# Cross-attention: rescheduling the V projection jobs and their PSUM copy-out within each quad's 32 steps

A Trainium2 kernel in raw Bass, reviewed for correctness before it was run.

## The reference

~~~python
import numpy as np
import jax
import jax.numpy as jnp
def _softmax(x, axis=-1):
    return jax.nn.softmax(x, axis=axis)
def _gelu(x):
    return jax.nn.gelu(x, approximate=True)
def _silu(x):
    return jax.nn.silu(x)
def _sigmoid(x):
    return jax.nn.sigmoid(x)
def _layernorm(x, axis=-1, eps=1e-05):
    m = jnp.mean(x, axis=axis, keepdims=True)
    v = jnp.var(x, axis=axis, keepdims=True)
    return (x - m) / jnp.sqrt(v + eps)
def _scatter_add(tgt, idx, src, axis=0):
    return tgt.at[idx].add(src)
def _segment_sum(src, seg, n):
    return jax.ops.segment_sum(src, seg, n)
kernel_name = 'mk_perceiver_d1_seqx_r4_237093'
def setup_inputs(seed: int=0):
    np.random.seed(seed)
    _w = jnp.asarray
    def _rec_inputs():
        import jax
        import jax.numpy as jnp
        _rk = jax.random.key(seed)
        x = -0.0002928 + 1 * jax.random.normal(jax.random.fold_in(_rk, 1), (4, 256, 256), jnp.float32)
        _lenS = 256 - jax.random.randint(jax.random.fold_in(_rk, 7), (4,), 0, max(1, 256 // 4) + 1, jnp.int32)
        _lenS2 = 4096 - jax.random.randint(jax.random.fold_in(_rk, 8), (4,), 0, max(1, 4096 // 4) + 1, jnp.int32)
        _ctx_768P = jax.random.normal(jax.random.fold_in(_rk, 11), (4, 16, 192), jnp.float32)
        _ctx_768c = jax.random.dirichlet(jax.random.fold_in(_rk, 511), 0.3 * jnp.ones((16,), jnp.float32), (4, 4096))
        _ctx_768t = jnp.einsum('bsk,bkd->bsd', _ctx_768c, _ctx_768P)
        _ctx_768t = _ctx_768t * jax.lax.rsqrt(jnp.mean(jnp.square(_ctx_768t)) + 1e-12) * 0.953939
        ctx_768 = -0.00055796 + 0.999787 * (_ctx_768t + 0.3 * jax.random.normal(jax.random.fold_in(_rk, 611), (4, 4096, 192), jnp.float32))
        return (x, ctx_768)
    x, ctx_768 = _rec_inputs()
    def _L0_xattn_setup():
        import jax, jax.numpy as jnp
        import numpy as np
        HEADS = 16
        DIM_HEAD = 64
        key = jax.random.key(seed)
        ks = jax.random.split(key, 7)
        b, n, m = (2, 512, 256)
        query_dim, context_dim = (256, 192)
        inner = HEADS * DIM_HEAD
        s_q = 1.0 / np.sqrt(query_dim)
        s_c = 1.0 / np.sqrt(context_dim)
        s_i = 1.0 / np.sqrt(inner)
        return {'x': jax.random.normal(ks[0], (b, n, query_dim), jnp.float32), 'context': jax.random.normal(ks[1], (b, m, context_dim), jnp.float32), 'Wq': jax.random.normal(ks[2], (query_dim, inner), jnp.float32) * s_q, 'Wk': jax.random.normal(ks[3], (context_dim, inner), jnp.float32) * s_c, 'Wv': jax.random.normal(ks[4], (context_dim, inner), jnp.float32) * s_c, 'Wo': jax.random.normal(ks[5], (inner, query_dim), jnp.float32) * s_i, 'bo': jax.random.normal(ks[6], (query_dim,), jnp.float32) * 0.01}
    _L0_xattn_all = _L0_xattn_setup()
    _L0_xattn_in = {k: v for k, v in _L0_xattn_all.items() if k in ('Wq', 'Wk', 'Wv', 'Wo', 'bo')}
    del _L0_xattn_all
    def _L0_attn_setup():
        import jax, jax.numpy as jnp
        import numpy as np
        B, T, HS, H, R = (4, 512, 256, 16, 16)
        D = HS // H
        LOGIT_01 = float(np.log(0.1 / 0.9))
        LOGIT_098 = float(np.log(0.98 / 0.02))
        def _rope_cos_sin(seq_len, dim, base=10000.0):
            half = dim // 2
            inv_freq = 1.0 / base ** (jnp.arange(half, dtype=jnp.float32) / half)
            freqs = jnp.arange(seq_len, dtype=jnp.float32)[:, None] * inv_freq[None, :]
            return (jnp.cos(freqs), jnp.sin(freqs))
        def _apply_rope(x, cos, sin):
            c = cos[None, :, None, :]
            s = sin[None, :, None, :]
            x1 = x[..., 0::2]
            x2 = x[..., 1::2]
            r1 = x1 * c - x2 * s
            r2 = x1 * s + x2 * c
            return jnp.stack((r1, r2), axis=-1).reshape(x.shape)
        key = jax.random.key(seed)
        ks = jax.random.split(key, 10)
        def rn(k, shape, s=0.02):
            return jax.random.normal(k, shape, dtype=jnp.float32) * s
        return {'x': jax.random.normal(ks[0], (B, T, HS), dtype=jnp.float32), 'q_w': rn(ks[1], (HS, HS)), 'k_w': rn(ks[2], (HS, HS)), 'v_w': rn(ks[3], (HS, HS)), 'Wq': rn(ks[4], (H, R, D), 0.05), 'Wk': rn(ks[5], (H, R, D), 0.05), 'g_w': rn(ks[6], (H * R, HS)), 'g_b': jnp.full((H * R,), LOGIT_01, dtype=jnp.float32), 'base_decay_logits': jnp.full((H, R), LOGIT_098, dtype=jnp.float32), 'out_w': rn(ks[7], (HS, HS)), 'out_b': jnp.zeros((HS,), dtype=jnp.float32), 'ln_g': jnp.ones((HS,), dtype=jnp.float32), 'ln_b': jnp.zeros((HS,), dtype=jnp.float32)}
    _L0_attn_all = _L0_attn_setup()
    _L0_attn_in = {k: v for k, v in _L0_attn_all.items() if k in ('q_w', 'k_w', 'v_w', 'Wq', 'Wk', 'g_w', 'g_b', 'base_decay_logits', 'out_w', 'out_b', 'ln_g', 'ln_b')}
    del _L0_attn_all
    def _L0_ffn_setup():
        import jax, jax.numpy as jnp
        import numpy as np
        D = 256
        H = 256
        E = 8
        K = 2
        I = 2 * 256
        ROUTE_SCALE = 1.0
        key = jax.random.key(seed)
        ks = jax.random.split(key, 12)
        s = lambda *sh: 1.0 / np.sqrt(sh[-1])
        return {'x': jax.random.normal(ks[0], (1, 512, D), jnp.float32), 'gate_w': jax.random.normal(ks[1], (E, D), jnp.float32) * s(E, D), 'w1': jax.random.normal(ks[2], (E, H, D), jnp.float32) * s(H, D), 'b1': jax.random.normal(ks[3], (E, H), jnp.float32) * 0.01, 'w2': jax.random.normal(ks[4], (E, D, H), jnp.float32) * s(D, H), 'b2': jax.random.normal(ks[5], (E, D), jnp.float32) * 0.01, 'w3': jax.random.normal(ks[6], (E, H, D), jnp.float32) * s(H, D), 'b3': jax.random.normal(ks[7], (E, H), jnp.float32) * 0.01, 'sw1': jax.random.normal(ks[8], (I, D), jnp.float32) * s(I, D), 'sw2': jax.random.normal(ks[9], (I, D), jnp.float32) * s(I, D), 'sw3': jax.random.normal(ks[10], (D, I), jnp.float32) * s(D, I)}
    _L0_ffn_all = _L0_ffn_setup()
    _L0_ffn_in = {k: v for k, v in _L0_ffn_all.items() if k in ('gate_w', 'w1', 'b1', 'w2', 'b2', 'w3', 'b3', 'sw1', 'sw2', 'sw3')}
    del _L0_ffn_all
    return {'x': x, 'ctx_768': ctx_768, 'L0_xattn_Wq': _L0_xattn_in['Wq'], 'L0_xattn_Wk': _L0_xattn_in['Wk'], 'L0_xattn_Wv': _L0_xattn_in['Wv'], 'L0_xattn_Wo': _L0_xattn_in['Wo'], 'L0_xattn_bo': _L0_xattn_in['bo'], 'L0_attn_q_w': _L0_attn_in['q_w'], 'L0_attn_k_w': _L0_attn_in['k_w'], 'L0_attn_v_w': _L0_attn_in['v_w'], 'L0_attn_Wq': _L0_attn_in['Wq'], 'L0_attn_Wk': _L0_attn_in['Wk'], 'L0_attn_g_w': _L0_attn_in['g_w'], 'L0_attn_g_b': _L0_attn_in['g_b'], 'L0_attn_base_decay_logits': _L0_attn_in['base_decay_logits'], 'L0_attn_out_w': _L0_attn_in['out_w'], 'L0_attn_out_b': _L0_attn_in['out_b'], 'L0_attn_ln_g': _L0_attn_in['ln_g'], 'L0_attn_ln_b': _L0_attn_in['ln_b'], 'L0_ffn_gate_w': _L0_ffn_in['gate_w'], 'L0_ffn_w1': _L0_ffn_in['w1'], 'L0_ffn_b1': _L0_ffn_in['b1'], 'L0_ffn_w2': _L0_ffn_in['w2'], 'L0_ffn_b2': _L0_ffn_in['b2'], 'L0_ffn_w3': _L0_ffn_in['w3'], 'L0_ffn_b3': _L0_ffn_in['b3'], 'L0_ffn_sw1': _L0_ffn_in['sw1'], 'L0_ffn_sw2': _L0_ffn_in['sw2'], 'L0_ffn_sw3': _L0_ffn_in['sw3']}
def reference(x, ctx_768, L0_xattn_Wq, L0_xattn_Wk, L0_xattn_Wv, L0_xattn_Wo, L0_xattn_bo, L0_attn_q_w, L0_attn_k_w, L0_attn_v_w, L0_attn_Wq, L0_attn_Wk, L0_attn_g_w, L0_attn_g_b, L0_attn_base_decay_logits, L0_attn_out_w, L0_attn_out_b, L0_attn_ln_g, L0_attn_ln_b, L0_ffn_gate_w, L0_ffn_w1, L0_ffn_b1, L0_ffn_w2, L0_ffn_b2, L0_ffn_w3, L0_ffn_b3, L0_ffn_sw1, L0_ffn_sw2, L0_ffn_sw3):
    import jax
    import jax.numpy as jnp
    def _L0_xattn_ref(x, context, Wq, Wk, Wv, Wo, bo):
        import jax, jax.numpy as jnp
        import numpy as np
        HEADS = 16
        DIM_HEAD = 64
        b, n, _ = x.shape
        h, d = (HEADS, DIM_HEAD)
        scale = d ** (-0.5)
        q = (x @ Wq).reshape(b, n, h, d).transpose(0, 2, 1, 3)
        k = (context @ Wk).reshape(b, -1, h, d).transpose(0, 2, 1, 3)
        v = (context @ Wv).reshape(b, -1, h, d).transpose(0, 2, 1, 3)
        sim = jnp.einsum('bhid,bhjd->bhij', q, k) * scale
        attn = jax.nn.softmax(sim, axis=-1)
        out = jnp.einsum('bhij,bhjd->bhid', attn, v)
        out = out.transpose(0, 2, 1, 3).reshape(b, n, h * d)
        return out @ Wo + bo
    def _L0_attn_ref(x, q_w, k_w, v_w, Wq, Wk, g_w, g_b, base_decay_logits, out_w, out_b, ln_g, ln_b):
        import jax, jax.numpy as jnp
        import numpy as np
        B, T, HS, H, R = (4, 512, 256, 16, 16)
        D = HS // H
        LOGIT_01 = float(np.log(0.1 / 0.9))
        LOGIT_098 = float(np.log(0.98 / 0.02))
        def _rope_cos_sin(seq_len, dim, base=10000.0):
            half = dim // 2
            inv_freq = 1.0 / base ** (jnp.arange(half, dtype=jnp.float32) / half)
            freqs = jnp.arange(seq_len, dtype=jnp.float32)[:, None] * inv_freq[None, :]
            return (jnp.cos(freqs), jnp.sin(freqs))
        def _apply_rope(x, cos, sin):
            c = cos[None, :, None, :]
            s = sin[None, :, None, :]
            x1 = x[..., 0::2]
            x2 = x[..., 1::2]
            r1 = x1 * c - x2 * s
            r2 = x1 * s + x2 * c
            return jnp.stack((r1, r2), axis=-1).reshape(x.shape)
        b, t, hs = x.shape
        h, r, d = Wq.shape
        q = (x @ q_w.T).reshape(b, t, h, d)
        k = (x @ k_w.T).reshape(b, t, h, d)
        v = (x @ v_w.T).reshape(b, t, h, d)
        cos, sin = _rope_cos_sin(t, d)
        q = _apply_rope(q, cos, sin)
        k = _apply_rope(k, cos, sin)
        q_r = jnp.einsum('bthd,hrd->bthr', q, Wq)
        k_r = jnp.einsum('bthd,hrd->bthr', k, Wk)
        g = jax.nn.sigmoid((x @ g_w.T + g_b).reshape(b, t, h, r))
        decay = jax.nn.sigmoid(base_decay_logits)[None, :, :, None]
        scale = 1.0 / jnp.sqrt(jnp.asarray(d, dtype=x.dtype))
        def step(M, inp):
            q_t, k_t, v_t, g_t = inp
            M = M * decay + jnp.einsum('bhr,bhd->bhrd', g_t * k_t * scale, v_t)
            y = jnp.einsum('bhr,bhrd->bhd', q_t, M)
            return (M, y)
        xs = (q_r.transpose(1, 0, 2, 3), k_r.transpose(1, 0, 2, 3), v.transpose(1, 0, 2, 3), g.transpose(1, 0, 2, 3))
        M0 = jnp.zeros((b, h, r, d), dtype=x.dtype)
        _, Y = jax.lax.scan(step, M0, xs)
        Y = Y.transpose(1, 0, 2, 3).reshape(b, t, hs)
        out = Y @ out_w.T + out_b
        hres = x + out
        mu = jnp.mean(hres, axis=-1, keepdims=True)
        var = jnp.mean((hres - mu) ** 2, axis=-1, keepdims=True)
        return (hres - mu) / jnp.sqrt(var + 1e-05) * ln_g + ln_b
    def _L0_ffn_ref(x, gate_w, w1, b1, w2, b2, w3, b3, sw1, sw2, sw3):
        import jax, jax.numpy as jnp
        import numpy as np
        D = 256
        H = 256
        E = 8
        K = 2
        I = 2 * 256
        ROUTE_SCALE = 1.0
        B, S, _ = x.shape
        xt = x.reshape(-1, D)
        logits = xt @ gate_w.T
        scores = jax.nn.softmax(logits.astype(jnp.float32), axis=-1)
        top_vals, idx = jax.lax.top_k(scores, K)
        weights = jnp.take_along_axis(scores, idx, axis=1).astype(x.dtype) * ROUTE_SCALE
        xs = xt[:, None, :] * weights[:, :, None]
        y = jnp.zeros_like(xt)
        for e in range(E):
            mask = (idx == e).astype(x.dtype)
            h = jax.nn.silu(jnp.einsum('tkd,hd->tkh', xs, w1[e]) + b1[e])
            x2 = jnp.einsum('tkh,dh->tkd', h, w2[e]) + b2[e]
            x3 = jnp.einsum('tkd,hd->tkh', xs, w3[e]) + b3[e]
            y = y + jnp.sum(x2 * x3 * mask[:, :, None], axis=1)
        z = jax.nn.silu(xt @ sw1.T) * (xt @ sw2.T) @ sw3.T
        return (y + z).reshape(B, S, D)
    x = x + _L0_xattn_ref(_layernorm(x, axis=-1), ctx_768, L0_xattn_Wq, L0_xattn_Wk, L0_xattn_Wv, L0_xattn_Wo, L0_xattn_bo)
    x = x + _L0_attn_ref(_layernorm(x, axis=-1), L0_attn_q_w, L0_attn_k_w, L0_attn_v_w, L0_attn_Wq, L0_attn_Wk, L0_attn_g_w, L0_attn_g_b, L0_attn_base_decay_logits, L0_attn_out_w, L0_attn_out_b, L0_attn_ln_g, L0_attn_ln_b)
    x = x + _L0_ffn_ref(_layernorm(x, axis=-1), L0_ffn_gate_w, L0_ffn_w1, L0_ffn_b1, L0_ffn_w2, L0_ffn_b2, L0_ffn_w3, L0_ffn_b3, L0_ffn_sw1, L0_ffn_sw2, L0_ffn_sw3)
    return x
_drawn_inputs = setup_inputs
def setup_inputs(seed=0):
    import zlib
    import numpy as np
    out = dict(_drawn_inputs(seed))
    spreads = {'L0_attn_g_b': (-2.1972246170043945, 0.6),
     'L0_attn_base_decay_logits': (3.891820192337036, 0.6),
     'L0_attn_out_b': (0.0, 0.8),
     'L0_attn_ln_g': (1.0, 0.2),
     'L0_attn_ln_b': (0.0, 0.1)}
    factors = {'L0_xattn_bo': 5.811,
     'L0_attn_q_w': 8.0,
     'L0_attn_k_w': 8.0,
     'L0_attn_v_w': 8.0,
     'L0_attn_Wq': 8.0,
     'L0_attn_Wk': 8.0,
     'L0_attn_g_w': 8.0,
     'L0_attn_out_w': 8.0,
     'L0_ffn_b1': 39.162,
     'L0_ffn_b2': 8.0,
     'L0_ffn_b3': 35.411}
    for name, (base, spread) in spreads.items():
        noise = np.random.default_rng([zlib.crc32(name.encode()), seed]).standard_normal(out[name].shape)
        drawn = base * np.exp(spread * noise) if base else spread * noise
        out[name] = jnp.asarray(drawn.astype(out[name].dtype))
    for name, factor in factors.items():
        out[name] = (out[name] * factor).astype(out[name].dtype)
    return out
~~~

## The kernel before

This version passed the check below.

Parts that the change does not touch are left out, as marked.

~~~python
import concourse.bass as bass
from concourse import mybir
from contextlib import ExitStack
F32 = mybir.dt.float32
F32R = mybir.dt.float32r
ALU = mybir.AluOpType
ACT = mybir.ActivationFunctionType
AX = mybir.AxisListType
P = 128
DM = 256
ROWS = 256
RT = ROWS // P
KEYS = 4096
CTX = 192
HEADS = 16
DH = 64
CH = 512
NC = KEYS // CH
KT = CH // P
QH = 4
NG = HEADS // QH
EPS = 1e-5
MROW = 64
M2 = 96
def cross_attention(nc, nb, top, d):
    ctx = ExitStack()
    with ctx:
        def sb(name, shape, dt=F32):
            return ctx.enter_context(nc.sbuf_tensor(name, shape, dt))
        def sem(name):
            return ctx.enter_context(nc.semaphore(name))
        x1, ident, ones = top["x1"], top["ident"], top["ones"]
        NR = nb * RT
        C = sb("C", [P, 3, KEYS], F32R)
        craw = sb("craw", [P, 2, CH])
        KH = sb("KH", [P, 2, NC, CH], F32R)
        KL = sb("KL", [P, 2, NC, CH], F32R)
        V = sb("V", [P, NC * KT, QH * DH])
        PR = sb("PR", [P, 2, KT * ROWS])
        acc = sb("acc", [P, 2, KT * ROWS])
        wk = sb("wk", [P, 2, 4, P], F32R)
        wv = sb("wv", [P, 4, QH * DH], F32R)
        wq = sb("wq", [P, 2, 2, P])
        wo = sb("wo", [P, 2, 2, DM])
        Q1 = sb("Q1", [P, 2, 2, ROWS], F32R)
        Q2 = sb("Q2", [P, 2, 2, ROWS], F32R)
        qs = sb("qs", [P, ROWS])
        qh = sb("qh", [P, ROWS], F32R)
        amx = sb("amx", [P, 2, RT, NC])
        nmx = sb("nmx", [P, 2, RT])
        accf = sb("accf", [P, 2, ROWS])
        Ot = sb("Ot", [P, 2, ROWS])
        rl = sb("rl", [P, 2 * RT])
        zero = sb("zero", [P, 1])
        warm = sb("warm", [P, 1])
        xnT = sb("xnT_sb", [P, 2, ROWS])
        bo = sb("bo_sb", [P, DM])
        st6, mv, rs = sb("st6", [P, NR, 6]), sb("mv", [P, NR, 2]), sb("rs", [P, NR])
        flat = lambda t: t.rearrange("p a n -> p (a n)")
        xin = flat(PR[:, :, :]).rearrange("p (r n) -> p r n", n=DM)[:, 0:NR, :]
        raw = flat(V[:, :, :])
        rawk, rawv = raw[:, 0:2048], raw[:, 2048:4096]
        xnT_all = raw[:, 6144:6144 + 2 * nb * ROWS].rearrange("p (t n) -> p t n", t=2)
        kh = KH[:, :, NC // 2:, :].rearrange("p s c n -> p s (c n)")
        kl = KL[:, :, NC // 2:, :].rearrange("p s c n -> p s (c n)")
        crawb = [craw[:, :, :]] + [acc[:, h, :].rearrange("p (a n) -> p a n", a=2) for h in range(2)]
        BUFS = len(crawb)
        ps = ctx.enter_context(nc.psum_tensor("ps1", [P, 8, 512], F32))
        psS, psK, psA, psO, psV, psM = ps[:, 0:2, :], ps[:, 2, :], ps[:, 3:5, :], ps[:, 5, :], ps[:, 6, :], ps[:, 7, :]
        x_in, c_in = sem("x_in"), sem("c_in")
        wkraw_in, wvraw_in, wk_st, wv_st = sem("wkraw_in"), sem("wvraw_in"), sem("wk_st"), sem("wv_st")
        whi, wlo, xst, xn_in = sem("whi"), sem("wlo"), sem("xst"), sem("xn_in")
        init, filled = sem("init"), sem("filled")
        craw_in = [sem(f"craw_in{i}") for i in range(BUFS)]
        chi, cready = sem("chi"), sem("cready")
        wk_in = [sem(f"wk_in{i}") for i in range(2)]
        wq_in = [sem(f"wq_in{i}") for i in range(2)]
        wo_in = [sem(f"wo_in{i}") for i in range(2)]
        wv_in = sem("wv_in")
        k_ps, k_hi, k_lo = sem("k_ps"), sem("k_hi"), sem("k_lo")
        a_ps, a_max = sem("a_ps"), sem("a_max")
        s_ps, p_ready, pv_done = sem("s_ps"), sem("p_ready"), sem("pv_done")
        acc_done, fold_done = sem("acc_done"), sem("fold_done")
        o_sb = sem("o_sb")
        l_ps, rl_ready, out_ps, x_added = sem("l_ps"), sem("rl_ready"), sem("out_ps"), sem("x_added")
        q_ps, q_sb, q_hi, q_ready = sem("q_ps"), sem("q_sb"), sem("q_hi"), sem("q_ready")
        m_ready, m_ps, m_row = sem("m_ready"), sem("m_ps"), sem("m_row")
        v_ps, v_sb = sem("v_ps"), sem("v_sb")
        ln = norm_sems(sem, "n1")
        HS = 2 * 2 * NC
        V_JOB = {}
        for u in range(2 * NC):
            t = 18 + 9 * u // 5
            V_JOB[t % HS] = (u, t < HS)
        V_FIRST = sum(late for _, late in V_JOB.values())
        def loops(eng, quad):
            if nb > 1:
                with eng.Fori(0, nb - 1) as b:
                    with eng.Fori(0, NG - 1) as g:
                        quad(b * NG + g, b, g, False, False)
                    quad(b * NG + (NG - 1), b, NG - 1, True, False)
            with eng.Fori(0, NG - 1) as g:
                quad(g + (nb - 1) * NG, nb - 1, g, False, False)
            quad(nb * NG - 1, nb - 1, NG - 1, False, True)
        block = ctx.enter_context(nc.Block())
        @block.sync
        def _(sp):
            def load_ctx(b, c, buf):
                sp.dma_start(crawb[buf], d["ctx"][bass.ds(b, 1), c].rearrange("o p t n -> p (o t) n")).then_inc(craw_in[buf], 16)
            def load_wk(p, slot):
                sp.dma_start(wk[:, slot, :, :].bitcast(F32), d["wk_split"][bass.ds(p, 1)].rearrange("o p t m -> p (o t) m")).then_inc(wk_in[slot], 16)
            def load_wq(p, slot):
                sp.dma_start(wq[:, slot, :, :], d["wq"][bass.ds(p, 1)].rearrange("o p t m -> p (o t) m")).then_inc(wq_in[slot], 16)
            def load_wo(p, slot):
                sp.dma_start(wo[:, slot, :, :], d["wo"][bass.ds(p, 1)].rearrange("o p h m -> p (o h) m")).then_inc(wo_in[slot], 16)
            def load_wv(g):
                sp.dma_start(wv[:].bitcast(F32), d["wv_split"][bass.ds(g, 1)].rearrange("o p t m -> p (o t) m")).then_inc(wv_in, 16)
            def load_xnT(b):
                sp.dma_start(xnT[:], d["xnT"][bass.ds(b, 1)].rearrange("o p t n -> p (o t) n")).then_inc(xn_in, 16)
            sp.dma_start(xin, d["x"]).then_inc(x_in, 16)
            sp.dma_start(rawk, d["wk"]).then_inc(wkraw_in, 16)
            load_ctx(0, 0, 0)
            sp.dma_start(ident[:], d["ident"]).then_inc(c_in, 16)
            sp.dma_start(rawv, d["wv"]).then_inc(wvraw_in, 16)
            load_ctx(0, 1, 1)
            load_ctx(0, 2, 2)
            sp.dma_start(bo[:], d["bo"]).then_inc(c_in, 16)
            for p in range(2):
                load_wq(p, p)
            wks = kh.bitcast(F32).rearrange("p s (t h m) -> p s t h m", t=2, h=HEADS // 2)
            wvs = kl.bitcast(F32).rearrange("p s (t g m) -> p s t g m", t=2, g=NG)
            sp.wait_ge(wlo, 1)
            for p in range(2):
                for k in range(2):
                    sp.dma_start(wk[:, p, 2 * k:2 * k + 2, :].bitcast(F32), wks[:, k, :, p, :]).then_inc(wk_in[p], 16)
            for t in range(4):
                sp.dma_start(d["wk_split"][:, :, t, :].rearrange("h p m -> p h m"), wks[:, t // 2, t % 2, :, :]).then_inc(wk_st, 16)
            def load_first_ctx(c):
                sp.wait_ge(cready, c - BUFS + 1)
                load_ctx(0, c, c % BUFS)
            load_first_ctx(BUFS)
            sp.wait_ge(ln["t_sb"], NR)
            sp.dma_start(xnT[:], xnT_all[:, :, 0:ROWS]).then_inc(xn_in, 16)
            sp.wait_ge(wlo, 2)
            for k in range(2):
                sp.dma_start(wv[:, 2 * k:2 * k + 2, :].bitcast(F32), wvs[:, k, :, 0, :]).then_inc(wv_in, 16)
            load_first_ctx(BUFS + 1)
            load_first_ctx(BUFS + 2)
            for t in range(4):
                sp.dma_start(d["wv_split"][:, :, t, :].rearrange("g p m -> p g m"), wvs[:, t // 2, t % 2, :, :]).then_inc(wv_st, 16)
            for b in range(nb):
                sp.dma_start(d["xnT"][b], xnT_all[:, :, b * ROWS:b * ROWS + ROWS]).then_inc(xst, 16)
# ... lines 153 to 158 left out
            sp.wait_ge(xst, 16 * nb)
            def quad(it, b, g, last, final):
                for pi in range(2):
                    p = it * 2 + pi
                    of_next = lambda k: (g * 2 + pi + k) % (HEADS // 2)
                    if not final:
                        sp.wait_ge(k_ps, NC * p + NC)
                        load_wk(of_next(2), pi)
                        sp.wait_ge(q_ps, p + 1)
                        load_wq(of_next(2), pi)
                    if pi == 1 and not final:
                        sp.wait_ge(v_ps, it * 16 + 16)
                        load_wv((g + 1) % NG)
                    if last and pi == 0:
                        sp.wait_ge(q_ps, p + 2)
                        load_xnT(b + 1)
                        for c in range(NC):
                            sp.wait_ge(cready, b * NC + NC + c)
                            load_ctx(b + 1, c, 0)
                    if not (final and pi == 1):
                        sp.wait_ge(out_ps, 2 * p + 3)
                        load_wo(of_next(1), (pi + 1) % 2)
            loops(sp, quad)
        @block.tensor
        def _(pe):
# ... lines 184 to 197 left out
            def guess(slot, h, c, before):
                for t in range(RT):
                    if before is not None:
                        pe.wait_ge(a_max, before + t - 1)
                    pe.matmul(psA[:, t, :], Q1[:, slot, h, t * P:t * P + P], KH[:, h, c, :],
                              start=True, stop=True).then_inc(a_ps, 1)
            def project_v(u):
                for k in range(2):
                    t = 2 * u + k
                    mm = split_product(psV[:, k * 256:k * 256 + 256], lambda _, c: C[:, c, t * P:t * P + P],
                                       lambda w, _: wv[:, w, :])
                mm.then_inc(v_ps, 1)
            def scores_part(part, slot, h, c, k, start=True):
                out = psS[:, k // 2, (k % 2) * ROWS:(k % 2) * ROWS + ROWS]
# ... lines 212 to 226 left out
            def weighted_sum(hd, h, c):
                for k in range(KT):
                    half = k % 2
                    mm = pe.matmul(psO[half * DH:half * DH + DH, h * ROWS:h * ROWS + ROWS], V[:, c * KT + k, hd * DH:hd * DH + DH],
                                   PR[:, h, k * ROWS:k * ROWS + ROWS],
                                   start=(c == 0 and k < 2 and h == 0), stop=(c == NC - 1 and k >= 2), skip_group_check=True)
                mm.then_inc(pv_done, 1)
            def row_sums():
# ... lines 235 to 279 left out
            def quad(it, b, g, last, final):
                for t in range(HS):
                    pi, c, h = t // (2 * NC), t % (2 * NC) // 2, t % 2
                    p, T = it * 2 + pi, it * HS + t
                    nslot = (pi + 1) % 2
                    chunk = NC * p + c
                    nchunk = chunk + NC
                    more = not (final and pi == 1)
                    def sum_before():
                        pe.wait_ge(p_ready, T + 1)
                        u = (t - 1) % HS
                        if t > 0 and pi == 0:
                            pe.wait_ge(v_sb, it * 16 + 2 * (u % (2 * NC) // 2) + 2)
                        if t % (2 * NC) == 1:
                            pe.wait_ge(o_sb, p + 1)
                        weighted_sum(u // (2 * NC) * 2 + u % 2, u % 2, u % (2 * NC) // 2)
                    def next_keys():
                        if c == 0:
                            pe.wait_ge(wk_in[nslot], (it + 2 + pi) * 16)
                        if last and pi == 1:
                            pe.wait_ge(cready, b * NC + NC + c + 1)
                        pe.wait_ge(k_lo, 2 * nchunk)
                        project_k(nslot, c)
                    def next_guess(slot, k, n, c):
                        pe.wait_ge(k_hi, 4 * n + k + 3)
                        guess(slot, k, c, 4 * n + 2 * k)
                    def v_job():
                        u, ahead = V_JOB[t]
                        if u == 0:
                            pe.wait_ge(wv_in, (it + 3) * 16)
                        pe.wait_ge(v_sb, (it + ahead) * 16 + u)
                        project_v(u)
                    v_now = t in V_JOB and not (final and V_JOB[t][1])
                    if c == 0 and h == 0:
                        pe.wait_ge(x_added, 4 * p + 4)
                        if more:
                            pe.wait_ge(wq_in[nslot], (it + 1 + pi) * 16)
                            if last and pi == 1:
                                pe.wait_ge(xn_in, (b + 2) * 16)
                            project_q(nslot)
                        next_guess(pi, 0, nchunk - 1, NC - 1)
                        sum_before()
                        next_guess(pi, 1, nchunk - 1, NC - 1)
                        pe.wait_ge(p_ready, T + 1)
                        scores_without_max(pi, 0)
                        pe.wait_ge(m_ready, 2 * p + 1)
                        if more:
                            pe.wait_ge(q_sb, p + 2)
                        max_row(0)
                        if v_now:
                            v_job()
                        pe.wait_ge(m_row, 2 * p + 1)
                        scores_with_max(pi, 0)
                    elif c == 0:
                        if more:
                            next_keys()
                        pe.wait_ge(m_ready, 2 * p + 2)
                        max_row(1)
                        pe.wait_ge(p_ready, T + 1)
                        scores_without_max(pi, 1)
                        pe.wait_ge(m_row, 2 * p + 2)
                        scores_with_max(pi, 1)
                        sum_before()
                    else:
                        pe.wait_ge(k_lo, 2 * chunk + h + 1)
                        pe.wait_ge(p_ready, T + 1)
                        scores(pi, h, c)
                        if not more:
                            sum_before()
                        elif h == 0:
                            if c == 1:
                                pe.wait_ge(q_ready, p + 2)
                            next_guess(nslot, 0, nchunk - 1, c - 1)
                            sum_before()
                            next_guess(nslot, 1, nchunk - 1, c - 1)
                        else:
                            next_keys()
                            sum_before()
                    if v_now and not (c == 0 and h == 0):
                        v_job()
                    if c == 2 and h == 0:
                        pe.wait_ge(fold_done, 4 * p + 4)
                        row_sums()
                    if c in (3, 4) and h == 0:
                        pe.wait_ge(rl_ready, p + 1)
                        pe.wait_ge(x_added, 4 * p + 2 * (c - 3) + 4)
                        pe.wait_ge(wo_in[nslot], (it + 1) * 16)
                        project_out(nslot, c - 3)
            loops(pe, quad)
            pairs = nb * HEADS // 2
            pe.wait_ge(p_ready, pairs * 2 * NC + 1)
            weighted_sum(QH - 1, 1, NC - 1)
            pe.wait_ge(fold_done, 4 * pairs + 4)
            pe.wait_ge(x_added, 4 * pairs + 4)
            row_sums()
            pe.wait_ge(rl_ready, pairs + 1)
            pe.wait_ge(wo_in[1], (nb * NG + 1) * 16)
            pe.wait_ge(o_sb, pairs + 1)
            for h in range(2):
                pe.wait_ge(x_added, 4 * pairs + 2 * h + 4)
                project_out(1, h)
        @block.scalar
        def _(act):
            norm_sqrt(act, ln, rs)
            act.wait_ge(wkraw_in, 16)
            act.activation(kh[:, 0, :], rawk, ACT.Copy).then_inc(whi, 1)
            copy_rows(act, ln, NR, lambda r: ps[:, r % 4, :], xnT_all)
            def context_hi(c, buf):
                act.activation(C[:, 0:3:2, c * CH:c * CH + CH], crawb[buf], ACT.Copy).then_inc(chi, 1)
            def keys_hi(c, h):
                own = slice(h * DH, h * DH + DH)
                act.activation(KH[own, h, c, :], psK[own], ACT.Copy).then_inc(k_hi, 1)
            def keys_hi_twice(c, before):
                for h in range(2):
                    own, other = slice(h * DH, h * DH + DH), slice((1 - h) * DH, (1 - h) * DH + DH)
                    act.wait_ge(k_hi, before + h + 1)
                    act.activation(KH[other, h, c, :], KH[own, h, c, :].bitcast(F32), ACT.Copy).then_inc(k_hi, 1)
            def scale_q():
                act.activation(qs[:], psM[:, 0:ROWS], ACT.Copy, scale=float(DH) ** -0.5).then_inc(q_sb, 1)
            def copy_max(slot, h):
                act.activation(Q2[MROW:MROW + 1, slot, h, :], psM[MROW:MROW + 1, ROWS:2 * ROWS], ACT.Copy).then_inc(m_row, 1)
            def first_context_hi(c):
                act.wait_ge(craw_in[c % BUFS], 16 * (c // BUFS) + 16)
                context_hi(c, c % BUFS)
            first_context_hi(0)
            act.wait_ge(wvraw_in, 16)
            act.activation(kl[:, 0, :], rawv, ACT.Copy).then_inc(whi, 1)
            for c in range(1, BUFS):
                first_context_hi(c)
            act.wait_ge(q_ps, 1)
            scale_q()
            for c in range(NC):
                if c == NC // 2:
                    act.wait_ge(wk_st, 64)
                    act.wait_ge(wk_in[0], 32)
                    act.wait_ge(wk_in[1], 32)
                act.wait_ge(k_ps, c + 1)
                keys_hi(c, 0)
# ... lines 418 to 422 left out
            act.sem_inc(p_ready, 1)
            def quad(it, b, g, last, final):
                for t in range(HS):
                    pi, c, h = t // (2 * NC), t % (2 * NC) // 2, t % 2
                    p, T = it * 2 + pi, it * HS + t
                    nchunk = NC * (p + 1) + c
                    more = not (final and pi == 1)
                    if t == 0:
                        act.activation(warm[:], zero[:], ACT.Exp)
                    if c == 0 and h == 0:
                        if more:
                            act.wait_ge(q_ps, p + 2)
# ... lines 435 to 440 left out
                        act.activation(flat(Ot[:, :, :]), psO, ACT.Copy).then_inc(o_sb, 1)
                    if c == 0 and h == 1 and more:
                        act.wait_ge(k_ps, nchunk + 1)
                        keys_hi(c, 0)
# ... lines 445 to 447 left out
                    act.activation(PR[:, h, :], flat(psS), ACT.Exp).then_inc(p_ready, 1)
                    if c == 0 and h == 0:
                        act.wait_ge(m_ps, 2 * p + 3)
                        copy_max(pi, 1)
                    if h == 1 and more:
                        if c > 0:
                            act.wait_ge(k_ps, nchunk + 1)
                            keys_hi(c, 0)
                        keys_hi(c, 1)
                        keys_hi_twice(c, 4 * nchunk)
                    if last and 4 <= t < 4 + 2 * NC and h == 0:
                        k = (t - 4) // 2
                        act.wait_ge(craw_in[0], 16 * -(-NC // BUFS) + (b * NC + k + 1) * 16)
                        act.wait_ge(k_ps, NC * (it * 2 + 1) + k + 1)
                        context_hi(k, 0)
            loops(act, quad)
# ... lines 464 to 468 left out
        def _(dve):
# ... lines 470 to 472 left out
                dve.tensor_tensor(C[DH:, 2, k], crawb[buf][DH:, 1, :], C[DH:, 2, k].bitcast(F32), ALU.subtract).then_inc(cready, 1)
            def keys_lo(c, h):
                dve.tensor_tensor(KL[0:DH, h, c, :], psK[h * DH:h * DH + DH], KH[h * DH:h * DH + DH, h, c, :].bitcast(F32), ALU.subtract).then_inc(k_lo, 1)
            def chunk_max(h, c, t):
                dve.tensor_reduce(amx[:, h, t, c:c + 1], psA[:, t, :], AX.X, ALU.max).then_inc(a_max, 1)
            def negate_max(h):
                dve.tensor_reduce(nmx[:, h, :], amx[:, h, :, :], AX.X, ALU.max, negate=True).then_inc(m_ready, 1)
            def copy_v(u):
                dve.tensor_copy(flat(V[:, 2 * u:2 * u + 2, :]), psV).then_inc(v_sb, 1)
            def split_q(slot, before):
                dve.tensor_copy(qh[:], qs[:]).then_inc(q_hi, 1)
                dve.wait_ge(q_hi, before + 1)
                for h in range(2):
                    own = slice(h * DH, h * DH + DH)
                    dve.tensor_copy(Q1[0:DH, slot, h, :], qh[own, :].bitcast(F32))
                    dve.tensor_copy(Q2[0:DH, slot, h, :], qh[own, :].bitcast(F32))
                    ins = dve.tensor_tensor(Q1[DH:, slot, h, :], qs[own, :], qh[own, :].bitcast(F32), ALU.subtract)
                ins.then_inc(q_ready, 1)
            dve.wait_ge(x_in, 16)
            norm_vector(dve, ln, NR, lambda r: xin[:, r, :], lambda r: x1[:, RT + r, :], st6, mv, rs)
            dve.wait_ge(whi, 1)
            dve.tensor_tensor(kh[:, 1, :], rawk, kh[:, 0, :].bitcast(F32), ALU.subtract).then_inc(wlo, 1)
            def first_context_lo(c):
                dve.wait_ge(chi, c + 1)
                context_lo(c, c % BUFS)
            first_context_lo(0)
            dve.wait_ge(whi, 2)
            dve.tensor_tensor(kl[:, 1, :], rawv, kl[:, 0, :].bitcast(F32), ALU.subtract).then_inc(wlo, 1)
            for c in range(1, BUFS):
                first_context_lo(c)
            dve.wait_ge(q_sb, 1)
            split_q(0, 0)
            dve.wait_ge(ln["t_ps"], NR)
            dve.wait_ge(c_in, 32)
            dve.tensor_tensor(x1[:, RT:, :], xin, bo[:, :].unsqueeze(1).to_broadcast([P, NR, DM]), ALU.add).then_inc(init, 1)
            for c in range(NC):
                if c == NC // 2:
                    dve.wait_ge(wv_st, 64)
                    dve.wait_ge(wv_in, 32)
                if c < NC - 1:
                    for h in range(2):
                        dve.wait_ge(k_hi, 4 * c + h + 1)
                        keys_lo(c, h)
                for h in range(2):
                    if c > 0:
                        for t in range(RT):
                            dve.wait_ge(a_ps, 4 * (c - 1) + 2 * h + t + 1)
                            chunk_max(h, c - 1, t)
                    if h == 0 and c < V_FIRST:
                        dve.wait_ge(v_ps, c + 1)
                        copy_v(c)
                if c + BUFS < NC:
                    first_context_lo(c + BUFS)
            def quad(it, b, g, last, final):
                for t in range(HS):
                    pi, c, h = t // (2 * NC), t % (2 * NC) // 2, t % 2
                    p = it * 2 + pi
                    nchunk = NC * (p + 1) + c
                    more = not (final and pi == 1)
                    if h == 0 and (more or c == 0):
                        n = nchunk - 1
                        for k in range(2):
                            if c == 1:
                                dve.wait_ge(m_ready, 2 * p + 2)
                            for r in range(RT):
                                dve.wait_ge(a_ps, 4 * n + 2 * k + r + 1)
                                chunk_max(k, (c - 1) % NC, r)
                            if c == 0:
                                dve.wait_ge(a_max, 4 * n + 2 * k + 2)
                                dve.wait_ge(m_ps, 2 * p + 1)
                                negate_max(k)
                                if k == 0:
                                    for j in range(2):
                                        dve.wait_ge(k_hi, 4 * n + j + 1)
                                        keys_lo(NC - 1, j)
                    elif h == 1 and more:
                        if c == 0:
                            dve.wait_ge(q_sb, p + 2)
                            split_q((pi + 1) % 2, p + 1)
                        if c < NC - 1:
                            for j in range(2):
                                dve.wait_ge(k_hi, 4 * nchunk + j + 1)
                                keys_lo(c, j)
                    if t in V_JOB and not (final and V_JOB[t][1]):
                        u, ahead = V_JOB[t]
                        dve.wait_ge(v_ps, (it + ahead) * 16 + u + 1)
                        copy_v(u)
                    if c == 2 and h == 0:
                        dve.wait_ge(l_ps, p + 1)
                        dve.wait_ge(x_added, 4 * p + 4)
                        dve.reciprocal(rl[:, :], psM[:, 0:2 * RT]).then_inc(rl_ready, 1)
                    if c in (3, 4) and h == 0:
                        k = c - 3
                        dve.wait_ge(rl_ready, p + 1)
                        dve.wait_ge(out_ps, 2 * p + k + 2)
                        dve.wait_ge(x_added, 4 * p + 2 * k + 4)
                        add_rows((p + NC - 1) // NC, k)
                    if last and 4 <= t < 4 + 2 * NC and h == 0:
                        k = (t - 4) // 2
                        dve.wait_ge(chi, b * NC + NC + k + 1)
                        context_lo(k, 0)
            def add_rows(slot, h):
                for t in range(RT):
                    row = x1[:, bass.ds(slot * RT + t, 1), :].rearrange("p o n -> p (o n)")
                    dve.scalar_tensor_tensor(out=row, in0=psM[:, t * DM:t * DM + DM], scalar=rl[:, 2 * h + t:2 * h + t + 1], in1=row,
                                             op0=ALU.mult, op1=ALU.add).then_inc(x_added, 1)
            dve.wait_ge(filled, 6)
            dve.sem_inc(x_added, 4)
            loops(dve, quad)
            pairs = nb * HEADS // 2
            dve.wait_ge(l_ps, pairs + 1)
            dve.wait_ge(x_added, 4 * pairs + 4)
            dve.reciprocal(rl[:, :], psM[:, 0:2 * RT]).then_inc(rl_ready, 1)
            dve.wait_ge(rl_ready, pairs + 1)
            for h in range(2):
                dve.wait_ge(out_ps, 2 * pairs + h + 2)
                dve.wait_ge(x_added, 4 * pairs + 2 * h + 4)
                add_rows(nb, h)
            dve.wait_ge(x_added, 4 * pairs + 8)
        @block.gpsimd
        def _(pool):
            pool.memset(ones[:], 1.0)
            pool.memset(zero[:], 0.0)
            pool.memset(accf[:, :, :], 1.0)
            pool.memset(x1[:, 0:RT, :], 0.0).then_inc(filled, 1)
            pool.wait_ge(filled, 1)
            pool.memset(Q2[MROW:M2].bitcast(F32), 0.0).then_inc(filled, 1)
            pool.wait_ge(filled, 2)
            pool.wait_ge(wv_st, 64)
            pool.wait_ge(wv_in, 32)
            pool.memset(KL[MROW:M2].bitcast(F32), 0.0).then_inc(filled, 1)
            pool.wait_ge(filled, 3)
            pool.memset(KL[MROW:MROW + 1].bitcast(F32), 1.0).then_inc(filled, 1)
            pool.wait_ge(filled, 4)
            pool.wait_ge(init, 1)
            pool.memset(PR[:, 1, :], 0.0).then_inc(filled, 1)
            pool.wait_ge(xst, 16 * nb)
            pool.wait_ge(xn_in, 16)
            pool.memset(V[:, 28:32, :], 0.0).then_inc(filled, 1)
            pool.wait_ge(cready, NC)
            pool.wait_ge(filled, 6)
            pool.sem_inc(acc_done, 2)
            pool.sem_inc(fold_done, 4)
            def quad(it, b, g, last, final):
                for t in range(HS):
                    pi, c, h = t // (2 * NC), t % (2 * NC) // 2, t % 2
                    p, T = it * 2 + pi, it * HS + t
                    pool.wait_ge(p_ready, T + 2)
                    if c == 0:
# ... lines 622 to 665 left out
def recurrence(nc, nb, top, d):
    x1, ident = top["x1"], top["ident"]
    NR = nb * RT
    N = nb * ROWS
    HALVES = max(1, N // 512)
    W = N // HALVES
    G = 2
    ctx = ExitStack()
    with ctx:
        def sb(name, shape, dt=F32):
            return ctx.enter_context(nc.sbuf_tensor(name, shape, dt))
        def sem(name):
            return ctx.enter_context(nc.semaphore(name))
# ... lines 679 to 701 left out
        M = sb("M", [P, 2, N])
# ... lines 703 to 706 left out
        ps = ctx.enter_context(nc.psum_tensor("ps2", [P, 8, 512], F32))
# ... lines 708 to 712 left out
        vhi, vlo, dec_ready, dect_ready, selr = sem("vhi"), sem("vlo"), sem("dec_ready"), sem("dect_ready"), sem("selr")
        v_ps, kv_ready, m_done, qm_ready, y_ps, y_sb = (sem(x) for x in ("vb_ps", "kv_ready", "m_done", "qm_ready", "y_ps", "y_sb"))
        o_ps, h_ready, scaled, fin = sem("o_ps"), sem("h_ready"), sem("scaled"), sem("fin2")
        ub = sem("ub")
        pairs = [(g, hf) for g in range(G) for hf in range(HALVES)]
        NJ = len(pairs)
# ... lines 719 to 734 left out
        def _(pe):
# ... lines 736 to 764 left out
            def broadcast_v(j, g, dd):
                for hf in range(HALVES):
                    out = ps[:, 2 * (j % 2) + hf, 0:W]
                    pe.matmul(out, selvr[:, dd, :], vh[:, g, cols(hf)], start=True, stop=False)
                    mm = pe.matmul(out, selvr[:, dd, :], vl[:, g, cols(hf)], start=False, stop=True)
                mm.then_inc(v_ps, 1)
            def sum_r(j, g, dd):
                k, e = dd // 4, dd % 4
# ... lines 773 to 817 left out
        def _(dve):
# ... lines 819 to 838 left out
            for j in range(32):
                g = j // 16
                if j >= 2:
                    dve.wait_ge(m_done, j - 1)
                dve.wait_ge(v_ps, j + 1)
                dve.tensor_tensor(kv[:, j % 2, :].rearrange("p (a n) -> p a n", a=HALVES), ps[:, 2 * (j % 2):2 * (j % 2) + HALVES, 0:W],
                                  kk[:, g, :].rearrange("p (a n) -> p a n", a=HALVES), ALU.mult).then_inc(kv_ready, 1)
# ... lines 846 to 871 left out
def experts(nc, nb, top, d, out):
    x2, ident = top["x1"], top["ident"]
    NR = nb * RT
    N = nb * ROWS
    HALVES = max(1, N // 512)
    W = N // HALVES
    E = 8
    ctx = ExitStack()
    with ctx:
        def sb(name, shape, dt=F32):
            return ctx.enter_context(nc.sbuf_tensor(name, shape, dt))
        def sem(name):
            return ctx.enter_context(nc.semaphore(name))
# ... lines 885 to 913 left out
        ps = ctx.enter_context(nc.psum_tensor("ps3", [P, 8, 512], F32))
# ... lines 915 to 928 left out
        NJ = len(jobs)
# ... lines 930 to 1021 left out
        def _(act):
# ... lines 1023 to 1044 left out
            def split_weights(e, k, loads):
                act.wait_ge(we_in[k], loads)
                if not isinstance(e, int):
                    act.wait_ge(x2_ps, (e - 1) * NJ + 1)
                act.activation(flat(wes[:, k, 0, :, :, :]), flat(we[:, k, :, :, :]), ACT.Copy).then_inc(we_hi, 1)
# ... lines 1050 to 1069 left out
        def _(dve):
# ... lines 1071 to 1084 left out
            logits = ps[:, 0, 0:NR * E].rearrange("p (r e) -> p r e", e=E)
            link(dve.tensor_reduce(mx[:, :], logits, AX.X, ALU.max))
            link(dve.tensor_tensor(lg[:, :, :], logits, rows(mx), ALU.subtract))
            dve.wait_ge(ex, 1)
# ... lines 1089 to 1093 left out
            for k in range(2):
                link(dve.tensor_reduce(mx[:, :], score[:, :, :], AX.X, ALU.max))
                link(dve.tensor_tensor(hot[:, :, :], score[:, :, :], rows(mx), ALU.is_ge))
                link(dve.scalar_tensor_tensor(out=cand[:, :, :], in0=hot[:, :, :], scalar=-float(E), in1=order, op0=ALU.mult, op1=ALU.add))
# ... lines 1098 to 1172 left out
def build(nc, nb, d, x1_out):
    top_ctx = ExitStack()
    with top_ctx:
        def sb(name, shape, dt=F32):
            return top_ctx.enter_context(nc.sbuf_tensor(name, shape, dt))
# ... lines 1178 to 1182 left out
NB = 4
SCRATCH = {"xnT": (NB, P, 2, ROWS), "wk_split": (HEADS // 2, P, 4, P), "wv_split": (NG, P, 4, QH * DH), "wm_rows": (16, NB * ROWS)}
def layout(I, nb):
    import numpy as np
    A = {}
# ... lines 1188 to 1209 left out
    A["rope"] = np.stack([np.tile(cos[dd // 2], (1, 2)), np.tile(sin[dd // 2], (1, 2)) * np.where(dd % 2, -1, 1).astype(f)[:, None]], 1)
# ... lines 1211 to 1234 left out
def kernel(**inputs):
# ... lines 1236 to 1240 left out
    d = {n: nc.dram_tensor("in_" + n, a.shape, F32, kind="ExternalInput").ap() for n, a in arrays.items()}
    d |= {n: nc.dram_tensor(n, shape, F32).ap() for n, shape in SCRATCH.items()}
    out = nc.dram_tensor("out_0", (P, NB * RT, DM), F32, kind="ExternalOutput").ap()
# ... lines 1244 to 1247 left out
~~~

## The change

The V tiles for the next quad of heads are projected in sixteen jobs spread over the current and next quad, so that each overwrites tiles the weighted sum has finished with. The new schedule places almost every job on an even step (`h == 0`), where the tensor engine has no key projection to do. On those steps with c > 0 the projection is issued right after the previous step's weighted sum and before the second guess. The vector engine copies the result between the two chunk maxima, so its order matches.

~~~diff
--- before.py
+++ after.py
@@ -89,9 +89,9 @@
         ln = norm_sems(sem, "n1")
         HS = 2 * 2 * NC
         V_JOB = {}
         for u in range(2 * NC):
-            t = 18 + 9 * u // 5
+            t = max(18 + u, 16 + 2 * u)
             V_JOB[t % HS] = (u, t < HS)
         V_FIRST = sum(late for _, late in V_JOB.values())
         def loops(eng, quad):
             if nb > 1:
@@ -350,13 +350,15 @@
                             if c == 1:
                                 pe.wait_ge(q_ready, p + 2)
                             next_guess(nslot, 0, nchunk - 1, c - 1)
                             sum_before()
+                            if v_now:
+                                v_job()
                             next_guess(nslot, 1, nchunk - 1, c - 1)
                         else:
                             next_keys()
                             sum_before()
-                    if v_now and not (c == 0 and h == 0):
+                    if v_now and h == 1:
                         v_job()
                     if c == 2 and h == 0:
                         pe.wait_ge(fold_done, 4 * p + 4)
                         row_sums()
@@ -528,16 +530,23 @@
                     pi, c, h = t // (2 * NC), t % (2 * NC) // 2, t % 2
                     p = it * 2 + pi
                     nchunk = NC * (p + 1) + c
                     more = not (final and pi == 1)
+                    def copy_v_of_step():
+                        if t in V_JOB and not (final and V_JOB[t][1]):
+                            u, ahead = V_JOB[t]
+                            dve.wait_ge(v_ps, (it + ahead) * 16 + u + 1)
+                            copy_v(u)
                     if h == 0 and (more or c == 0):
                         n = nchunk - 1
                         for k in range(2):
                             if c == 1:
                                 dve.wait_ge(m_ready, 2 * p + 2)
                             for r in range(RT):
                                 dve.wait_ge(a_ps, 4 * n + 2 * k + r + 1)
                                 chunk_max(k, (c - 1) % NC, r)
+                            if c > 0 and k == 0:
+                                copy_v_of_step()
                             if c == 0:
                                 dve.wait_ge(a_max, 4 * n + 2 * k + 2)
                                 dve.wait_ge(m_ps, 2 * p + 1)
                                 negate_max(k)
@@ -552,12 +561,10 @@
                         if c < NC - 1:
                             for j in range(2):
                                 dve.wait_ge(k_hi, 4 * nchunk + j + 1)
                                 keys_lo(c, j)
-                    if t in V_JOB and not (final and V_JOB[t][1]):
-                        u, ahead = V_JOB[t]
-                        dve.wait_ge(v_ps, (it + ahead) * 16 + u + 1)
-                        copy_v(u)
+                    if c == 0 or h == 1:
+                        copy_v_of_step()
                     if c == 2 and h == 0:
                         dve.wait_ge(l_ps, p + 1)
                         dve.wait_ge(x_added, 4 * p + 4)
                         dve.reciprocal(rl[:, :], psM[:, 0:2 * RT]).then_inc(rl_ready, 1)
~~~

## The check

The check is the build for the chip, then a run in the instruction-level simulator with its race detector on. The run must end, and the outputs must be finite and agree with the reference within bounds. The ways it can end:

A. it passes
B. a data race: two accesses to the same memory (SBUF, PSUM or DRAM) that nothing orders, a PSUM bank conflict among them
C. a semaphore race: a wait that different increments can meet, or an increment or clear that is not ordered with a wait and can change what the wait sees
D. deadlock or hang: instructions wait on each other for ever, whether the build finds the cycle, the simulator stops, or the run times out
E. NaN or inf turns up in an output or on the way
F. wrong values: finite, but they differ from the reference by more than the check allows
G. a read of memory that was never written or still holds another tile's data, or an access out of bounds
H. the build refuses the kernel: no space, an operand or instruction that the hardware rules do not allow, or a check of the builder such as low-precision accumulation
I. the chip stops the program with an error

## The review, before the run

Constants: NC = 8, HS = 32, KT = 4. Job `u` writes V tiles 2u and 2u+1, which belong to chunk u//2.

**Schedule.** `max(18 + u, 16 + 2 * u)` gives 18, 19, 20, 22, 24, 26, 28, 30 for u = 0..7. For u = 8..15 it gives 32..46, which is 0, 2, …, 14 modulo 32. The sixteen keys are distinct. Jobs 0..7 are still the `ahead` ones, so `V_FIRST` stays 8 and the prologue counts hold.

**V overwritten too early (least trusted place).** Chunk c of the second pair is summed for its two heads at steps 17+2c and 18+2c. Job u therefore may not precede the sum at step 18+2(u//2).
- u=0 at 18 and u=2 at 20 are exactly tight. In the new branch `v_job()` follows `sum_before()`, so the reads come first in PE order, and `v_ps` gates `copy_v`.
- u=1 at 19 follows step 18's sum. u=3 at 22 and later jobs have slack.
- Jobs 8..15 replace chunks 4..7, whose last sum of the previous quad is at step 0 of the new one (chunk 7). Job 14 first touches chunk 7 at step 12.

**V read too early.** `sum_before` in the first pair waits for `it * 16 + 2 * (u % (2 * NC) // 2) + 2`. The last demand is 16 copies at step 15, and job 15 runs at step 14. At step 13 it needs 14 copies, and job 13 ran at step 10. The second pair is covered by the step-15 wait.

**PE and DVE order on even steps with c > 0.** PE issues guess 0, the weighted sum, `project_v`, then guess 1. DVE does two maxima for k=0, the copy, then two maxima for k=1. Guess 1 waits for `a_max` 4n+1 and 4n+2, both produced before DVE blocks on `v_ps`. `v_job` waits only for copies from earlier steps and, at job 0, for `wv_in`. No cycle.

**Exactly one job and one copy per scheduled step.**
- Step 0 keeps its place on both engines.
- Step 19 uses the `h == 1` path on both.
- Other even steps use the new places.
- In the final quad's second pair `more` is false. All its jobs are `ahead`, so `v_now` and the DVE condition are both false. In its first pair `more` is true, so the DVE block that holds the copy is entered.
- `v_ps` and `v_sb` each rise by 16 per quad, by one engine each.

**psV (bank 6).** PE rewrites it only after `wait_ge(v_sb, (it + ahead) * 16 + u)`. Guess, K and O use other banks, so moving the projection between two closed guess groups clears no live accumulation bits.

**Context replacement in a `last` quad.** `context_hi(k)` waits for `k_ps` of step 2k+1.
- Old chunk 7 is read by jobs 14 and 15 at steps 12 and 14, before step 15's `project_k`.
- Chunk 6 is read at 8 and 10, before 13.
- Chunk 5 is read at 4 and 6, before 11.
- Chunk 4 is read at 0 and 2, before 9.

For the new batch, chunk c is awaited through `cready` in `next_keys` at step 17+2c. Job 0 at 18 follows the wait at 17, and job 2 at 20 follows the wait at 19. Job 4 at 24 follows the wait at 21, and job 6 at 28 the wait at 23. Tight, but ordered.

**wv reload.** SP waits for `v_ps` `it * 16 + 16`, now reached at step 14, and job 0 waits for `wv_in` at step 18. In a `last` quad SP first needs `cready` from DVE step 16, which does not depend on PE step 18. No deadlock.

**Other.** Shapes, dtypes, operands and arithmetic order are unchanged. `copy_v_of_step` is called inside the iteration that defines it, so its closure sees the right `t`. `reciprocal`, `add_rows` and `project_out` still follow the copies in matching order.

Chances: A 94%, B 2%, C 0.5%, D 2%, E 0.3%, F 0.7%, G 0.2%, H 0.2%, I 0.1%.

Forecast: A.

## The result

The version passed the check.

## Which parts matter

Each of these was run through the same check:

- the change without its part at lines 93 to 93 (from `t = 18 + 9 * u // 5`) of the kernel before: passed the check
- the change without its part at lines 556 to 559 (from `if t in V_JOB and not (final and V_JOB[t][1]):`) of the kernel before: failed with a data race ("RaceCondition: Single-core race (core 0) / WRITE(V) without proper synchronization with prior op WRITE(V) which is DVE instruction #123, but this WRITE is only synchronized with DVE instructions through #122. / Prior Instruction I-8173 : DVE TensorCopy wait:S[v_ps]>=R[DVE_tmp_8170] out=[dt.float32@V_set+4608:[[8192, 128], [1, 512]]] in=[dt.float32@ps1_set+3072:[[4096, 128], [1, 512]]]  update:S[v_sb]++1")

## Why

The change keeps sixteen V jobs per cycle and moves both where they fall and where even steps with c > 0 issue them.

**One copy per job.** On even steps with c > 0 the copy now sits after the k = 0 maxima (`if c > 0 and k == 0:`). Steps with c = 0 or h = 1 use `if c == 0 or h == 1:`. The two conditions are disjoint and cover every step that holds a job. The final quad skips the second pair's jobs, because all of those are `ahead`.

A run decides this place. With the old copy block kept, jobs on even steps with c > 0 are copied twice, and the detector reports two unordered writes of `V`.
- The tool's offset 4608 is 18 tiles of 256, so 2u = 18 and u = 9.
- Job 9 falls at 34, which is step 2. That is the first even step with c > 0 in a quad.
- Both copies wait for the same `v_ps` value, and nothing makes the second wait for the first.
- Counted from the code, fourteen jobs would also raise `v_sb` twice, weakening later waits on it.

In the shipped version, successive copies write different tiles. A tile comes round again only after PE has waited for `v_sb`, projected again and raised `v_ps`.

**Old V still being read.** Step 18 sums chunk 0 for the last time and job 0 replaces tiles 0 and 1 in that same step. Step 20 and job 2 stand the same way for chunk 1.
- `v_job()` comes after `sum_before()` on PE, and `copy_v` waits for `v_ps`, which the projection's last matmul raises. The Trainium skill's TensorE page ("TensorE: Matmul & The Clock Gate") says matmuls complete in program order, so the sum has read V by then.
- Putting `v_job()` before `sum_before()` would leave the copy unordered with that read (not run).
- Using `16 + 2 * u` without the `18 + u` term would put job 0 at step 16, before chunk 0's sums at 17 and 18 (not run).

**New V ready in time.** The sum at step 15 waits for `v_sb` of `it * 16 + 16`, and job 15 runs at step 14. With `18 + 2 * u` instead, job 15 would fall at step 16. PE reaches the step-15 wait first in code order, and the projection that would lead to the sixteenth copy stands behind it. PE would wait for ever (not run).

**Context tiles in a `last` quad.** Job 15 reads chunk 7 at step 14. ScalarE replaces it only after the `k_ps` increment of step 15. In the new batch, `next_keys` waits for chunk 0's `cready` at step 17, before job 0 at 18.

**Bank 6.** Within the quads, PE rewrites `psV` only after `wait_ge(v_sb, (it + ahead) * 16 + u)`. The guesses write `psA`, banks 3 and 4, so moving the projection between them touches no open group.

**The new spread.** The run without the line-93 part also passed, so the new placement is correct with the old spread too. The formula is not needed for correctness.

**Not settled.** No run removes the PE edits or the early DVE copy alone. Nothing shown measures whether the new order is faster. Lines left out were not examined.

## On a chip

The pass covers ordering and values in the simulator; no run on a chip and no timing is shown. The Trainium skill's "ScalarE: Activation LUTs" page measures `exp` off by up to 165 ULP on trn2 for inputs in [1, 2), and nothing shown says how closely the simulator reproduces that for the softmax here.

## The review in hindsight

The forecast was right. The deciding step was "Exactly one job and one copy per scheduled step", which checked the PE and DVE conditions against each other for step 0, step 19, the other even steps and the final quad. The failing run breaks exactly this pairing: job 9 at step 2 is copied twice once the old block stays.

The review named early overwriting of V as the least trusted place and closed it with the order of `sum_before()` and `v_job()`. Every run shown keeps that order, so none shows what breaking it does. The one-step margin at steps 14 and 15 was found as well.

One statement is loose: "`v_ps` and `v_sb` each rise by 16 per quad, by one engine each." In the final quad the eight `ahead` jobs are skipped, so each rises by 8 there, and the prologue supplies the other 8. This harms nothing, because no printed wait in the final quad asks `v_ps` or `v_sb` for more than `it * 16 + 16`, which jobs 8 to 15 reach.

## What to carry to other kernels

When an operation moves to a new place under new conditions, check that the old and new conditions together run it exactly once for every case. The run that kept the old copy block failed with two unordered writes of the same `V` tiles by one engine. Here the detector did not take the program order of two VectorE copies that write the same bytes as an order between them, and the `v_ps` wait that both share did not order them either. When a change moves both a schedule and a place, check each alone: here the new place passed with the old schedule too.
